# Startup path of a two-layer attention and mixture-of-experts kernel: finer input loads, weight preparation moved into the first pipelined phase, and shifted emission points

A Trainium2 kernel in raw Bass, reviewed for correctness before it was run.

## The reference

~~~python
import numpy as np
import jax
import jax.numpy as jnp
def _softmax(x, axis=-1):
    return jax.nn.softmax(x, axis=axis)
def _gelu(x):
    return jax.nn.gelu(x, approximate=True)
def _silu(x):
    return jax.nn.silu(x)
def _sigmoid(x):
    return jax.nn.sigmoid(x)
def _layernorm(x, axis=-1, eps=1e-05):
    m = jnp.mean(x, axis=axis, keepdims=True)
    v = jnp.var(x, axis=axis, keepdims=True)
    return (x - m) / jnp.sqrt(v + eps)
def _scatter_add(tgt, idx, src, axis=0):
    return tgt.at[idx].add(src)
def _segment_sum(src, seg, n):
    return jax.ops.segment_sum(src, seg, n)
kernel_name = 'mk_prb_d2_jaxref_r8_26be14'
def setup_inputs(seed: int=0):
    np.random.seed(seed)
    _w = jnp.asarray
    def _L0_attn_setup():
        import jax, jax.numpy as jnp
        import numpy as np
        EMBED_DIM = 128
        NUM_HEADS = 16
        BATCH = 4
        SEQ = 512
        key = jax.random.key(seed)
        ks = jax.random.split(key, 5)
        scale = 0.02
        E = EMBED_DIM
        x = jax.random.normal(ks[0], (BATCH, SEQ, E), dtype=jnp.float32)
        Wq = jax.random.normal(ks[1], (E, E), dtype=jnp.float32) * scale
        Wk = jax.random.normal(ks[2], (E, E), dtype=jnp.float32) * scale
        Wv = jax.random.normal(ks[3], (E, E), dtype=jnp.float32) * scale
        Wo = jax.random.normal(ks[4], (E, E), dtype=jnp.float32) * scale
        z = jnp.zeros((E,), dtype=jnp.float32)
        return {'x': x, 'Wq': Wq, 'bq': z, 'Wk': Wk, 'bk': z, 'Wv': Wv, 'bv': z, 'Wo': Wo, 'bo': z}
    _L0_attn_in = _L0_attn_setup()
    def _L0_ffn_setup():
        import jax, jax.numpy as jnp
        import numpy as np
        HIDDEN = 128
        N_EXPERTS = 8
        TOP_K = 2
        INTER = 176
        N_SHARED = 2
        SCALE = 1.0
        key = jax.random.key(seed)
        ks = jax.random.split(key, 9)
        s_h = 1.0 / np.sqrt(HIDDEN)
        s_i = 1.0 / np.sqrt(INTER)
        x = jax.random.normal(ks[0], (2, 256, HIDDEN), dtype=jnp.float32)
        gate_w = jax.random.uniform(ks[1], (N_EXPERTS, HIDDEN), jnp.float32, -s_h, s_h)
        wg = jax.random.uniform(ks[2], (N_EXPERTS, HIDDEN, INTER), jnp.float32, -s_h, s_h)
        wu = jax.random.uniform(ks[3], (N_EXPERTS, HIDDEN, INTER), jnp.float32, -s_h, s_h)
        wd = jax.random.uniform(ks[4], (N_EXPERTS, INTER, HIDDEN), jnp.float32, -s_i, s_i)
        si = INTER * N_SHARED
        s_si = 1.0 / np.sqrt(si)
        swg = jax.random.uniform(ks[5], (HIDDEN, si), jnp.float32, -s_h, s_h)
        swu = jax.random.uniform(ks[6], (HIDDEN, si), jnp.float32, -s_h, s_h)
        swd = jax.random.uniform(ks[7], (si, HIDDEN), jnp.float32, -s_si, s_si)
        return {'x': x, 'gate_w': gate_w, 'wg': wg, 'wu': wu, 'wd': wd, 'swg': swg, 'swu': swu, 'swd': swd}
    _L0_ffn_in = _L0_ffn_setup()
    def _L1_attn_setup():
        import jax, jax.numpy as jnp
        import numpy as np
        B, N, E, H = (2, 256, 128, 8)
        HID = 128
        D = HID // H
        EPS = 1e-08
        def rms_norm(x, scale):
            rms = jnp.linalg.norm(x, axis=-1, keepdims=True) * x.shape[-1] ** (-0.5)
            return scale * (x / (rms + EPS))
        key = jax.random.key(seed)
        ks = jax.random.split(key, 12)
        s = 0.02
        return {'x': jax.random.normal(ks[0], (B, N, E), jnp.float32), 'Wq': jax.random.normal(ks[1], (HID, E), jnp.float32) * s, 'bq': jnp.zeros((HID,), jnp.float32), 'Wk': jax.random.normal(ks[2], (HID, E), jnp.float32) * s, 'bk': jnp.zeros((HID,), jnp.float32), 'Wv': jax.random.normal(ks[3], (HID, E), jnp.float32) * s, 'bv': jnp.zeros((HID,), jnp.float32), 'Wu': jax.random.normal(ks[4], (HID, E), jnp.float32) * s, 'bu': jnp.zeros((HID,), jnp.float32), 'Wo': jax.random.normal(ks[5], (E, HID), jnp.float32) * s, 'bo': jnp.zeros((E,), jnp.float32), 'scale': jnp.ones((HID,), jnp.float32)}
    _L1_attn_in = _L1_attn_setup()
    def _L1_ffn_setup():
        import jax, jax.numpy as jnp
        import numpy as np
        TOP_K = 2
        key = jax.random.key(seed)
        ks = jax.random.split(key, 5)
        B, T, C, D, E = (2, 256, 128, 512, 8)
        init = 0.02
        return {'x': jax.random.normal(ks[0], (B, T, C), dtype=jnp.float32), 'w_router': jax.random.normal(ks[1], (E, C), dtype=jnp.float32) * init, 'w1': jax.random.normal(ks[2], (E, C, D), dtype=jnp.float32) * init, 'b1': jnp.zeros((E, D), dtype=jnp.float32), 'w2': jax.random.normal(ks[3], (E, D, C), dtype=jnp.float32) * init, 'b2': jnp.zeros((E, C), dtype=jnp.float32)}
    _L1_ffn_in = _L1_ffn_setup()
    _d = {'L0_attn_x': _L0_attn_in['x'], 'L0_attn_Wq': _L0_attn_in['Wq'], 'L0_attn_bq': _L0_attn_in['bq'], 'L0_attn_Wk': _L0_attn_in['Wk'], 'L0_attn_bk': _L0_attn_in['bk'], 'L0_attn_Wv': _L0_attn_in['Wv'], 'L0_attn_bv': _L0_attn_in['bv'], 'L0_attn_Wo': _L0_attn_in['Wo'], 'L0_attn_bo': _L0_attn_in['bo'], 'L0_ffn_gate_w': _L0_ffn_in['gate_w'], 'L0_ffn_wg': _L0_ffn_in['wg'], 'L0_ffn_wu': _L0_ffn_in['wu'], 'L0_ffn_wd': _L0_ffn_in['wd'], 'L0_ffn_swg': _L0_ffn_in['swg'], 'L0_ffn_swu': _L0_ffn_in['swu'], 'L0_ffn_swd': _L0_ffn_in['swd'], 'L1_attn_Wq': _L1_attn_in['Wq'], 'L1_attn_bq': _L1_attn_in['bq'], 'L1_attn_Wk': _L1_attn_in['Wk'], 'L1_attn_bk': _L1_attn_in['bk'], 'L1_attn_Wv': _L1_attn_in['Wv'], 'L1_attn_bv': _L1_attn_in['bv'], 'L1_attn_Wu': _L1_attn_in['Wu'], 'L1_attn_bu': _L1_attn_in['bu'], 'L1_attn_Wo': _L1_attn_in['Wo'], 'L1_attn_bo': _L1_attn_in['bo'], 'L1_attn_scale': _L1_attn_in['scale'], 'L1_ffn_w_router': _L1_ffn_in['w_router'], 'L1_ffn_w1': _L1_ffn_in['w1'], 'L1_ffn_b1': _L1_ffn_in['b1'], 'L1_ffn_w2': _L1_ffn_in['w2'], 'L1_ffn_b2': _L1_ffn_in['b2']}
    _x0 = _d['L0_attn_x']
    _d['L0_attn_x'] = jax.random.normal(jax.random.fold_in(jax.random.key(seed), 1), (32, 256, 128), dtype=_x0.dtype)
    del _x0
    return _d
def reference(L0_attn_x, L0_attn_Wq, L0_attn_bq, L0_attn_Wk, L0_attn_bk, L0_attn_Wv, L0_attn_bv, L0_attn_Wo, L0_attn_bo, L0_ffn_gate_w, L0_ffn_wg, L0_ffn_wu, L0_ffn_wd, L0_ffn_swg, L0_ffn_swu, L0_ffn_swd, L1_attn_Wq, L1_attn_bq, L1_attn_Wk, L1_attn_bk, L1_attn_Wv, L1_attn_bv, L1_attn_Wu, L1_attn_bu, L1_attn_Wo, L1_attn_bo, L1_attn_scale, L1_ffn_w_router, L1_ffn_w1, L1_ffn_b1, L1_ffn_w2, L1_ffn_b2):
    def _L0_attn_ref(x, Wq, bq, Wk, bk, Wv, bv, Wo, bo):
        import jax, jax.numpy as jnp
        import numpy as np
        EMBED_DIM = 128
        NUM_HEADS = 16
        BATCH = 4
        SEQ = 512
        B, S, E = x.shape
        H = NUM_HEADS
        D = E // H
        def proj(W, b):
            return (jnp.einsum('bse,fe->bsf', x, W) + b).reshape(B, S, H, D)
        q = jax.nn.elu(proj(Wq, bq)) + 1.0
        k = jax.nn.elu(proj(Wk, bk)) + 1.0
        v = proj(Wv, bv)
        kv = jnp.einsum('bshd,bshe->bhde', k, v)
        out = jnp.einsum('bshd,bhde->bshe', q, kv).reshape(B, S, E)
        out = jnp.einsum('bse,fe->bsf', out, Wo) + bo
        return out
    def _L0_ffn_ref(x, gate_w, wg, wu, wd, swg, swu, swd):
        import jax, jax.numpy as jnp
        import numpy as np
        HIDDEN = 128
        N_EXPERTS = 8
        TOP_K = 2
        INTER = 176
        N_SHARED = 2
        SCALE = 1.0
        B, S, H = x.shape
        xf = x.reshape(-1, H)
        T = xf.shape[0]
        logits = xf.astype(jnp.float32) @ gate_w.astype(jnp.float32).T
        scores = jax.nn.softmax(logits, axis=-1)
        topw, topi = jax.lax.top_k(scores, TOP_K)
        denom = topw.sum(axis=-1, keepdims=True) + 1e-20
        topw = topw / denom * SCALE
        wdense = jnp.zeros((T, N_EXPERTS), jnp.float32).at[jnp.arange(T)[:, None], topi].set(topw)
        hg = jnp.einsum('th,ehi->eti', xf, wg)
        hu = jnp.einsum('th,ehi->eti', xf, wu)
        eo = jnp.einsum('eti,eih->eth', jax.nn.silu(hg) * hu, wd)
        y = jnp.einsum('te,eth->th', wdense, eo)
        shared = jax.nn.silu(xf @ swg) * (xf @ swu) @ swd
        return (y + shared).reshape(B, S, H)
    def _L1_attn_ref(x, Wq, bq, Wk, bk, Wv, bv, Wu, bu, Wo, bo, scale):
        import jax, jax.numpy as jnp
        import numpy as np
        B, N, E, H = (2, 256, 128, 8)
        HID = 128
        D = HID // H
        EPS = 1e-08
        def rms_norm(x, scale):
            rms = jnp.linalg.norm(x, axis=-1, keepdims=True) * x.shape[-1] ** (-0.5)
            return scale * (x / (rms + EPS))
        n = x.shape[-2]
        q = x @ Wq.T + bq
        u = x @ Wu.T + bu
        k = x @ Wk.T + bk
        v = x @ Wv.T + bv
        u = jax.nn.silu(u)
        v = jax.nn.silu(v)
        to_heads = lambda t: t.reshape(*t.shape[:-1], H, D).swapaxes(-3, -2)
        q, k, v = map(to_heads, (q, k, v))
        q = jax.nn.elu(q)
        k = jax.nn.elu(k)
        mask = jnp.tril(jnp.ones((n, n), q.dtype))
        energy = jnp.einsum('bhnd,bhmd->bhnm', q, k) * mask
        out = jnp.einsum('bhnm,bhmd->bhnd', energy, v)
        out = out.swapaxes(-3, -2).reshape(*x.shape[:-1], HID)
        out = rms_norm(out, scale)
        out = u * out
        return out @ Wo.T + bo
    def _L1_ffn_ref(x, w_router, w1, b1, w2, b2):
        import jax, jax.numpy as jnp
        import numpy as np
        TOP_K = 2
        B, T, C = x.shape
        E = w_router.shape[0]
        xf = x.reshape(B * T, C)
        N = xf.shape[0]
        logits = jnp.einsum('nc,ec->ne', xf, w_router)
        probs = jax.nn.softmax(logits, axis=-1)
        topw, topi = jax.lax.top_k(probs, TOP_K)
        topw = topw / jnp.sum(topw, axis=-1, keepdims=True)
        wdense = jnp.zeros((N, E), dtype=xf.dtype)
        wdense = wdense.at[jnp.arange(N)[:, None], topi].set(topw)
        h = jax.nn.gelu(jnp.einsum('nc,ecd->ned', xf, w1) + b1[None, :, :], approximate=False)
        expert_out = jnp.einsum('ned,edc->nec', h, w2) + b2[None, :, :]
        out = jnp.einsum('ne,nec->nc', wdense, expert_out)
        return out.reshape(B, T, C)
    x = L0_attn_x
    xn = _layernorm(x, axis=-1)
    x = x + _L0_attn_ref(xn, L0_attn_Wq, L0_attn_bq, L0_attn_Wk, L0_attn_bk, L0_attn_Wv, L0_attn_bv, L0_attn_Wo, L0_attn_bo) + _L0_ffn_ref(xn, L0_ffn_gate_w, L0_ffn_wg, L0_ffn_wu, L0_ffn_wd, L0_ffn_swg, L0_ffn_swu, L0_ffn_swd)
    xn = _layernorm(x, axis=-1)
    x = x + _L1_attn_ref(xn, L1_attn_Wq, L1_attn_bq, L1_attn_Wk, L1_attn_bk, L1_attn_Wv, L1_attn_bv, L1_attn_Wu, L1_attn_bu, L1_attn_Wo, L1_attn_bo, L1_attn_scale) + _L1_ffn_ref(xn, L1_ffn_w_router, L1_ffn_w1, L1_ffn_b1, L1_ffn_w2, L1_ffn_b2)
    return x
_drawn_inputs = setup_inputs
def setup_inputs(seed=0):
    import zlib
    import numpy as np
    out = dict(_drawn_inputs(seed))
    spreads = {'L0_attn_bq': (0.0, 0.457),
     'L0_attn_bk': (0.0, 0.286),
     'L0_attn_bv': (0.0, 0.1),
     'L0_attn_bo': (0.0, 2.0),
     'L1_attn_bq': (0.0, 2.0),
     'L1_attn_bk': (0.0, 2.0),
     'L1_attn_bv': (0.0, 2.0),
     'L1_attn_bu': (0.0, 2.0),
     'L1_attn_bo': (0.0, 2.0),
     'L1_attn_scale': (1.0, 0.6),
     'L1_ffn_b1': (0.0, 2.0),
     'L1_ffn_b2': (0.0, 2.0)}
    factors = {'L0_attn_Wk': 2.681,
     'L0_ffn_gate_w': 8.0,
     'L0_ffn_wg': 8.0,
     'L0_ffn_wu': 8.0,
     'L0_ffn_wd': 8.0,
     'L0_ffn_swg': 8.0,
     'L0_ffn_swu': 8.0,
     'L0_ffn_swd': 8.0,
     'L1_attn_Wq': 21.827,
     'L1_attn_Wk': 31.052,
     'L1_attn_Wv': 23.415,
     'L1_attn_Wu': 8.0,
     'L1_attn_Wo': 8.0,
     'L1_ffn_w_router': 8.0,
     'L1_ffn_w1': 8.0,
     'L1_ffn_w2': 8.0}
    for name, (base, spread) in spreads.items():
        noise = np.random.default_rng([zlib.crc32(name.encode()), seed]).standard_normal(out[name].shape)
        drawn = base * np.exp(spread * noise) if base else spread * noise
        out[name] = jnp.asarray(drawn.astype(out[name].dtype))
    for name, factor in factors.items():
        out[name] = (out[name] * factor).astype(out[name].dtype)
    return out
~~~

## The kernel before

This version passed the check below.

Parts that the change does not touch are left out, as marked.

~~~python
from collections import deque
from contextlib import ExitStack
import concourse.bass as bass
import numpy as np
from concourse import mybir
from concourse.alu_op_type import AluOpType as ALU
F32 = mybir.dt.float32
I32 = mybir.dt.int32
BF16 = mybir.dt.bfloat16
ACT = mybir.ActivationFunctionType
AX = mybir.AxisListType.X
P = 128
B, S, C = 32, 256, 128
TOK = B * S
NT = TOK // P
GT = 4
NG = NT // GT
ST = 16
NS = NT // ST
gps = ST // GT
E = 8
K = 2
SLOTS = 512
SUB = SLOTS // P
NTILES = (K * TOK - E) // SLOTS + E
REGION = TOK + SLOTS
DUMMY = E * REGION
NDUMMY = NTILES - K * TOK // SLOTS
ROW = C + 2
TRASH = K * TOK
NPAD = E + NDUMMY
# ... lines 32 to 38 left out
FS = 352
FSC = [(0, 128), (128, 128), (256, 96)]
# ... lines 41 to 44 left out
LN_EPS = 1e-5
RMS_EPS = 1e-8
GATE_EPS = 1e-20
BIG = 3.0e38
# ... lines 49 to 72 left out
class Line:
    def __init__(self, engine, sem):
        self.e, self.sem, self.n, self.met = engine, sem, 0, {}
    def need(self, *marks):
        for sem, n in marks:
            if self.met.get(sem.name, 0) < n:
                self.e.wait_ge(sem, n)
                self.met[sem.name] = n
    def did(self, ins):
        self.n += 1
        ins.then_inc(self.sem, 1)
        return (self.sem, self.n)
class Arrival:
    def __init__(self, sem):
        self.sem, self.n = sem, 0
    def by(self, ins):
        self.n += 16
        ins.then_inc(self.sem, 16)
        return (self.sem, self.n)
    @property
    def all(self):
        return (self.sem, self.n)
class Slot:
    def __init__(self, ap, arrival=None):
        self.ap, self.freed, self.arrival = ap, (), arrival
class Ring:
    def __init__(self, slots):
        self.free = deque(slots)
    def has(self, n):
        return len(self.free) >= n
    def take(self):
# ... lines 104 to 107 left out
class Lane:
# ... lines 109 to 111 left out
    def turn(self):
# ... lines 113 to 118 left out
        return bool(self.works or self.active)
def emit(*lanes, until=None):
    for _ in range(20000):
        going = [lane.turn() for lane in lanes]
        if not any(going) or (until is not None and not (until.works or until.active)):
            return
    raise AssertionError("the lanes wait for each other")
def build(nc, t, out):
    const_np, at = constants()
    with ExitStack() as ctx:
        def sb(name, shape, dt=F32):
            return ctx.enter_context(nc.sbuf_tensor(name, shape, dt))
        def sem(name):
            return ctx.enter_context(nc.semaphore(name))
        pe = Line(nc.tensor, sem("pe_done"))
        dve = Line(nc.vector, sem("dve_done"))
        act = Line(nc.scalar, sem("act_done"))
        pool = Line(nc.gpsimd, sem("pool_done"))
        sp = Line(nc.sync, sem("sp_done"))
        sp_e, act_e, dve_e, pe_e, pool_e = sp.e, act.e, dve.e, pe.e, pool.e
        sent = nc.dram_tensor("sent", (DUMMY + NDUMMY * SLOTS, ROW), F32, kind="Internal").ap()
        padding = nc.dram_tensor("padding", (E * SLOTS, ROW), F32, kind="Internal").ap()
        back = nc.dram_tensor("back", (TRASH + NPAD * SLOTS, C), F32, kind="Internal").ap()
        X = sb("X", [P, NT, C])
# ... lines 143 to 145 left out
        w_attn0 = sb("w_attn0", [P, 4 * C])
        w_attn1 = sb("w_attn1", [P, 5 * C])
        w_shared = sb("w_shared", [P, 2 * FS + 3 * C])
        gates = sb("gates", [P, 2 * E])
        cols = sb("cols", [P, 5])
        bo1 = sb("bo1", [P, C])
        ones_bf = sb("ones_bf", [P, P], BF16)
# ... lines 153 to 160 left out
        banks = [Slot(ctx.enter_context(nc.psum_tensor(f"bank{i}", [P, 512], F32))) for i in range(8)]
        psum = Ring(banks)
        def ring(name, n, shape, dt=F32, dma=False):
            return Ring([Slot(sb(f"{name}{i}", shape, dt), Arrival(sem(f"{name}{i}_dma")) if dma else None)
                         for i in range(n)])
        rows_ring = ring("rows", 2, [P, ST, K, ROW], dma=True)
        big = ring("big", 15, [P, 512])
        stage = ring("stage", 3, [P, max(W0COLS, W1COLS)], dma=True)
        v_heads = ring("v_heads", 3, [P, HEADS32, GT, C])
        brow_slot = stage.free[0]
        brow = brow_slot.ap[0:1, 0:4 * C]
        x_in = t["x"].rearrange("(n p) c -> p n c", p=P)
        x_arrival = [Arrival(sem(f"x{s}_dma")) for s in range(NS)]
        const_arrival = Arrival(sem("const_dma"))
        weight_arrival = Arrival(sem("weight_dma"))
        x_here = []
        def load_x(s):
            a = x_arrival[s]
            for h in range(2):
                j = ST * s + 8 * h
                a.by(sp_e.dma_start(X[:, j:j + 8, :], x_in[:, j:j + 8, :]))
            x_here.append(a.all)
        load_x(0)
        for dst, src in ((consts[:], t["consts"]), (addresses[:], t["addresses"]), (pad_addresses[:], t["pad_addresses"]), (gates[:], t["gates"]),
                         (cols[:], t["cols"]), (brow, t["brow"])):
            const_arrival.by(act_e.dma_start(dst, src))
        consts_here = const_arrival.all
        for dst, src in ((w_attn0[:], t["w_attn0"]), (w_attn1[:], t["w_attn1"]),
                         (w_shared[:], t["w_shared"]), (bo1[:], t["bo1"])):
            weight_arrival.by(act_e.dma_start(dst, src))
        weights_here = weight_arrival.all
        for s in range(1, NS):
            load_x(s)
        dve.did(dve_e.memset(ones_bf[:], 1.0))
        dve.did(dve_e.memset(ones[:], 1.0))
        dve.need(consts_here)
        dve.did(dve_e.tensor_copy(before_bf[:], const("before")))
        dve.did(dve_e.tensor_scalar(bq0p1[:], cols[:, 0:1], 1.0, None, ALU.add))
        F32R = mybir.dt.float32r
        brow_hi, brow_lo, ones_r = sb("brow_hi", [1, 4 * C], F32R), sb("brow_lo", [1, 4 * C], F32R), sb("ones_r", [1, P], F32R)
        m = dve.did(dve_e.tensor_copy(brow_hi[:], brow))
        dve.need(m)
        dve.did(dve_e.tensor_tensor(brow_lo[:], brow, brow_hi[:].bitcast(F32), ALU.subtract))
        brow_slot.freed = (dve.did(dve_e.tensor_scalar(ones_r[:], brow[:, 0:P], 0.0, 1.0, ALU.mult, ALU.add)),)
        dve.need(weights_here)
        wo1s = w_attn1[:, 4 * C:5 * C]
        made = dve.did(dve_e.tensor_scalar(wo1s, w_attn1[:, 4 * C:5 * C], cols[:, 3:4], 0.5, ALU.mult, ALU.mult))
        made = dve.did(dve_e.tensor_scalar(w_shared[:, 2 * FS:], w_shared[:, 2 * FS:], 0.5, None, ALU.mult))
        pe.need(consts_here, weights_here, made)
        act.need(consts_here, weights_here, made)
        pad_arrival = Arrival(sem("pad_dma"))
        pads_slot = rows_ring.free[-1]
        pads = pads_slot.ap[:].rearrange("p t k c -> p (t k) c")[:, 0:E * SUB, :].rearrange("p (n s) c -> p n s c", s=SUB)
        pool.need(pool.did(pool_e.memset(pads, 0.0)), consts_here)
        m = pool.did(pool_e.tensor_copy(pads[:, 0:NDUMMY, :, C].bitcast(I32), pad_addresses[:, E:NPAD, :]))
        sp.need(m)
        m = pad_arrival.by(sp_e.dma_start(sent[DUMMY:DUMMY + NDUMMY * SLOTS, :].rearrange("(n p) c -> p n c", p=P),
                                          pads[:, 0:NDUMMY, :, :].rearrange("p n s c -> p (n s) c")))
        pool.need(m)
        m = pool.did(pool_e.tensor_copy(pads[:, :, :, C].bitcast(I32), pad_addresses[:, 0:E, :]))
        sp.need(m)
        pads_kept = pad_arrival.by(sp_e.dma_start(padding.rearrange("(n p) c -> p n c", p=P), pads.rearrange("p n s c -> p (n s) c")))
        pads_slot.freed = (pads_kept,)
        stats = sb("stats", [P, ST, 6])
# ... lines 225 to 229 left out
            pool.need(pool.did(pool_e.memset(ap[:], e)))
        R8 = [sb(f"route{i}", [P, ST, E]) for i in range(7)]
        choice_bf = sb("choice_bf", [P, ST, E], BF16)
        R1 = [sb(f"gatev{i}", [P, ST]) for i in range(10)]
        slot_i = [sb(f"slot{k}", [P, 2, ST], I32) for k in range(K)]
        scan = [sb(f"scan{i}", [P, 8 + ST, E]) for i in range(2)]
        base = [sb(f"base{i}", [P, E]) for i in range(2)]
        counts_8 = sb("counts_8", [1, 6, 8 + E])
        counts_i = sb("counts_i", [1, 2, E], I32)
        table_i = [sb(f"table_i{n}", [1, 2, NTILES], I32) for n in range(2)]
        starts_i = [sb(f"starts_i{n}", [1, E], I32) for n in range(2)]
        half_bu = sb("half_bu", [P, 1])
        dve.did(dve_e.tensor_scalar(half_bu[:], cols[:, 4:5], 0.5, None, ALU.mult))
        for slot in v_heads.free:
            slot.freed = (pool.did(pool_e.memset(slot.ap[:], 0.0)),)
        for i in range(2):
            scans_zero = dve.did(dve_e.memset(scan[i][:], 0.0))
        counts_zero = dve.did(dve_e.memset(counts_8[:], 0.0))
        dve.need(scans_zero, counts_zero)
        def power(out, v, exponent, v_ready):
            pool.need(*v_ready)
            return pool.did(pool_e.tensor_tensor(out, v, exponents[exponent][:, 0:v.shape[1]], ALU.pow))
        def normalise(layer, s, state):
            while not rows_ring.has(1):
                yield
            rows = state["rows"][s] = rows_ring.take()
            dve.need(*rows.freed)
            act.need(*rows.freed)
            chunks = [(a, a + GT) for a in range(0, ST, GT)] if s == 0 else [(0, ST)]
            for c0, c1 in chunks:
                for j in range(c0, c1):
                    g = s * gps + j // GT
                    while g not in state["X_done"]:
                        yield
                    dve.need(state["X_done"][g])
                    m = dve.did(dve_e.bn_stats(stats[:, j, :], X[:, ST * s + j, :]))
                    if j % GT == GT - 1:
# ... lines 267 to 270 left out
                dve.need(m)
                m = dve.did(dve_e.tensor_scalar(variance[:, c0:c1], moments[:, c0:c1, 1], LN_EPS, None, ALU.add))
                m = power(rstd[:, c0:c1], variance[:, c0:c1], -0.5, (m,))
                yield
                dve.need(m)
                for q in range(c0 // GT, c1 // GT):
                    g = s * gps + q
                    a, b = GT * q, GT * q + GT
                    for j in range(a, b):
                        m = dve.did(dve_e.tensor_scalar(rows.ap[:, j, 0, 0:C], X[:, ST * s + j, :], moments[:, j, 0:1],
                                                        rstd[:, j:j + 1], ALU.subtract, ALU.mult))
                    rows_ready = m
                    act.need(rows_ready)
                    state["copied"][s] = act.did(act_e.activation(rows.ap[:, a:b, 1, 0:C], rows.ap[:, a:b, 0, 0:C], ACT.Copy))
                    yield
                    while not psum.has(1):
                        yield
                    bank = psum.take()
                    pe.need(rows_ready, *bank.freed)
                    for j in range(a, b):
                        m = pe_e.transpose(bank.ap[:, (j - a) * P:(j - a + 1) * P], rows.ap[:, j, 0, 0:C], ident)
                    m = pe.did(m)
                    state["rows_read"][g] = rows_ready
                    yield
                    while layer == 1 and g not in state["xT_free"]:
                        yield
                    act.need(m, *state["xT_free"].get(g, ()))
                    m = act.did(act_e.activation(xT[:, GT * g:GT * g + GT, :].rearrange("p a b -> p (a b)"),
                                                 bank.ap[:], ACT.Copy))
                    psum.give(bank, m)
                    state["xT_ready"][g] = m
                    yield
        def route(layer, s, state):
            rows = state["rows"][s]
            while not psum.has(1):
                yield
            logits = psum.take()
            pe.need(*logits.freed, *(state["xT_ready"][s * gps + q] for q in range(gps)))
            for j in range(ST):
                m = pe_e.matmul(logits.ap[:, j * E:(j + 1) * E], xT[:, ST * s + j, :],
# ... lines 311 to 313 left out
            L = logits.ap[:, 0:ST * E].rearrange("p (a b) -> p a b", b=E)
# ... lines 315 to 326 left out
            v(dve_e.tensor_tensor(tmp, L, over_e(best), ALU.is_equal))
            v(dve_e.tensor_tensor(tmp, tmp, over_j(const("first")), ALU.mult))
            v(dve_e.tensor_reduce(second, tmp, AX, ALU.max))
            yield
            v(dve_e.tensor_tensor(m1, tmp, over_e(second), ALU.is_equal))
            v(dve_e.scalar_tensor_tensor(less, m1, -BIG, L, ALU.mult, ALU.add))
            v(dve_e.tensor_reduce(second, less, AX, ALU.max))
            yield
            v(dve_e.tensor_tensor(tmp, less, over_e(second), ALU.is_equal))
            v(dve_e.tensor_tensor(tmp, tmp, over_j(const("first")), ALU.mult))
            v(dve_e.tensor_reduce(e2, tmp, AX, ALU.max))
            v(dve_e.tensor_tensor(m2, tmp, over_e(e2), ALU.is_equal))
# ... lines 339 to 386 left out
        def send(layer, s, state):
            rows = state["rows"][s]
            pool.need(*state["routed"][s])
            for j in range(ST):
                for k in range(K):
                    m = rows.arrival.by(pool_e.indirect_dma_start(
                        out=sent, out_offset=bass.IndirectOffsetOnAxis(ap=slot_i[k][:, s % 2, j:j + 1], axis=0),
                        in_=rows.ap[:, j, k, :], in_offset=None))
                yield
            state["sent"][s % 2] = m
            rows_ring.give(rows, m)
        def plan(layer, state):
            last = base[NS % 2]
            scratch = stage.take()
            dve.need(*scratch.freed)
# ... lines 402 to 409 left out
            v(dve_e.tensor_tensor(n, last[0:1, :], const("regions")[0:1, :], ALU.subtract))
            v(dve_e.tensor_scalar(counts_i[:, 0, :], n, float(SLOTS - 1), None, ALU.add))
            v(dve_e.tensor_scalar(counts_i[:, 1, :], counts_i[:, 0, :], SLOTS.bit_length() - 1, None,
                                  ALU.logical_shift_right))
            v(dve_e.tensor_copy(nt, counts_i[:, 1, :]))
# ... lines 415 to 422 left out
            v(dve_e.tensor_tensor(past, tiles.unsqueeze(2).to_broadcast(shape),
                                  ends.unsqueeze(1).to_broadcast(shape), ALU.is_ge))
            v(dve_e.tensor_tensor(mine, past, nt.unsqueeze(1).to_broadcast(shape), ALU.mult))
            f = [table_f[:, i, :] for i in range(5)]
            v(dve_e.tensor_reduce(f[0], past, AX, ALU.add))
            v(dve_e.tensor_reduce(f[1], mine, AX, ALU.add))
            v(dve_e.tensor_tensor(f[2], tiles, f[1], ALU.subtract))
            v(dve_e.tensor_scalar(f[3], f[0], float(REGION), None, ALU.mult))
            v(dve_e.scalar_tensor_tensor(f[4], f[2], float(SLOTS), f[3], ALU.mult, ALU.add))
            v(dve_e.tensor_copy(table_i[layer][:, 1, :], f[4]))
            m = v(dve_e.tensor_scalar(table_i[layer][:, 0, :], f[0], float(E - 1), None, ALU.min))
            stage.give(scratch, m)
            sp.need(m, pads_kept)
            for e in range(E):
                r = sp_e.value_load(starts_i[layer][0:1, e:e + 1], min_val=0, max_val=DUMMY - SLOTS)
                pad_arrival.by(sp_e.dma_start(sent[bass.ds(r, SLOTS), :].rearrange("(s p) c -> p s c", p=P),
                                              padding[e * SLOTS:(e + 1) * SLOTS, :].rearrange("(s p) c -> p s c", p=P)))
                yield
        def add_bias(o, a, b):
            pe_e.matmul(o, ones_r[:], brow_hi[:, a:b], start=False, stop=False)
            return pe_e.matmul(o, ones_r[:], brow_lo[:, a:b], start=False, stop=True)
        def attention0(g, state):
            xg = xT[:, GT * g:GT * g + GT, :]
            pe.need(state["xT_ready"][g])
            while not psum.has(3):
                yield
            q_ps = psum.take()
            pe.need(*q_ps.freed)
            m_q = pe.did(pe_e.matmul(q_ps.ap[:], w_attn0[:, 0:C], xg.rearrange("p a b -> p (a b)"), start=True, stop=True))
            kv_ps, m_kv = [], []
            for h in range(2):
                bank = psum.take()
                pe.need(*bank.freed)
                for i in range(2):
                    o = bank.ap[:, 2 * C * i:2 * C * (i + 1)]
                    pe_e.matmul(o, xg[:, 2 * h + i, :], w_attn0[:, C:3 * C], start=True, stop=False)
                    m = add_bias(o, 0, 2 * C)
                kv_ps.append(bank)
                m_kv.append(pe.did(m))
            yield
            while not big.has(5):
                yield
            q, q_e = big.take(), big.take()
            act.need(m_q, *q_e.freed)
            m = act.did(act_e.activation(q_e.ap[:], q_ps.ap[:], ACT.Exp, bias=cols[:, 0:1]))
            dve.need(m)
            m = dve.did(dve_e.tensor_scalar(q_e.ap[:], q_e.ap[:], 1.0, None, ALU.min))
            dve.need(m, *q.freed)
            q_ready = dve.did(dve_e.scalar_tensor_tensor(q.ap[:], q_ps.ap[:], bq0p1[:], q_e.ap[:], ALU.add, ALU.max))
# ... lines 472 to 475 left out
            for h in range(2):
# ... lines 477 to 479 left out
                    return s.ap[:, c0:c1].rearrange("p (a b) -> p a b", b=C)
                act.need(m_kv[h], *k_e.freed)
                m = act.did(act_e.activation(half(k_e), src[:, :, 0:C], ACT.Exp))
                act.need(*v.freed)
                v_ready.append(act.did(act_e.activation(half(v), src[:, :, C:2 * C], ACT.Copy)))
                dve.need(m)
                m = dve.did(dve_e.tensor_scalar(half(k_e), half(k_e), 1.0, None, ALU.min))
                dve.need(m, v_ready[h], *k.freed)
                k_ready.append(dve.did(dve_e.scalar_tensor_tensor(half(k), src[:, :, 0:C], 1.0, half(k_e), ALU.add, ALU.max)))
                psum.give(kv_ps[h], k_ready[h])
            big.give(k_e, *k_ready)
            yield
            while not psum.has(1):
                yield
            kv_bank = psum.take()
            pe.need(*kv_bank.freed)
            for h in range(2):
                pe.need(k_ready[h], v_ready[h])
                for i in range(2):
                    sl = slice((2 * h + i) * C, (2 * h + i + 1) * C)
                    m = pe_e.matmul(kv_bank.ap[:, h * P:(h + 1) * P], v.ap[:, sl], k.ap[:, sl], start=(i == 0), stop=(i == 1))
            m = pe.did(m)
            big.give(k, m)
            big.give(v, m)
            while not big.has(1):
                yield
            kvT = big.take()
            dve.need(m, *kvT.freed)
            m = dve.did(dve_e.tensor_tensor(kvT.ap[:, 0:2 * P].rearrange("p (a b) -> p a b", b=P),
                                            kv_bank.ap[:, 0:2 * P].rearrange("p (a b) -> p a b", b=P),
                                            const("heads0").unsqueeze(1).to_broadcast([P, 2, P]), ALU.mult))
            psum.give(kv_bank, m)
            yield
            while not psum.has(1):
                yield
            mix_bank = psum.take()
            pe.need(m, *mix_bank.freed)
            for h in range(2):
                m = pe_e.matmul(mix_bank.ap[:, h * C:(h + 1) * C], kvT.ap[:, h * P:(h + 1) * P], w_attn0[:, 3 * C:4 * C],
                                start=True, stop=True)
            m = pe.did(m)
            big.give(kvT, m)
            while not big.has(1):
                yield
            mix = big.take()
# ... lines 525 to 527 left out
            yield
            while not psum.has(1):
                yield
            y = psum.take()
# ... lines 532 to 534 left out
                pe_e.matmul(o, q.ap[:, i * P:(i + 1) * P], mix.ap[:, (i // 2) * C:(i // 2 + 1) * C], start=True, stop=False)
                m = add_bias(o, 2 * C, 3 * C)
            m = pe.did(m)
            big.give(q, m)
            big.give(mix, m)
            xr = X[:, GT * g:GT * g + GT, :].rearrange("p a b -> p (a b)")
            dve.need(m, state["rows_read"][g])
            m = dve.did(dve_e.tensor_tensor(xr, xr, y.ap[:], ALU.add))
            psum.give(y, m)
            state["X_after"][g] = m
        def shared(g, state):
            xg = xT[:, GT * g:GT * g + GT, :].rearrange("p a b -> p (a b)")
            pe.need(state["xT_ready"][g])
            h = []
            for c0, n in FSC:
                while not (psum.has(2) and big.has(2)):
                    yield
                gate, up = psum.take(), psum.take()
                pe.need(*gate.freed)
                m_g = pe.did(pe_e.matmul(gate.ap[0:n, :], w_shared[:, c0:c0 + n], xg, start=True, stop=True))
                pe.need(*up.freed)
                m_u = pe.did(pe_e.matmul(up.ap[0:n, :], w_shared[:, FS + c0:FS + c0 + n], xg, start=True, stop=True))
                s, hc = big.take(), big.take()
                act.need(m_g, *s.freed)
                m = act.did(act_e.activation(s.ap[0:n, :], gate.ap[0:n, :], ACT.Tanh, scale=0.5))
                yield
                dve.need(m)
                m = dve.did(dve_e.scalar_tensor_tensor(s.ap[0:n, :], s.ap[0:n, :], 1.0, gate.ap[0:n, :], ALU.add, ALU.mult))
                psum.give(gate, m)
                dve.need(m, m_u, *hc.freed)
                m = dve.did(dve_e.tensor_tensor(hc.ap[0:n, :], s.ap[0:n, :], up.ap[0:n, :], ALU.mult))
                psum.give(up, m)
                big.give(s, m)
                h.append((hc, m, n))
                yield
            state["xT_free"][g] = (m_u,)
            while not psum.has(1):
                yield
            y = psum.take()
            pe.need(*y.freed, *(m for _, m, _ in h))
            for i in range(GT):
                for c, (hc, _, n) in enumerate(h):
                    m = pe_e.matmul(y.ap[:, i * C:(i + 1) * C], hc.ap[0:n, i * P:(i + 1) * P],
                                    w_shared[0:n, 2 * FS + c * C:2 * FS + (c + 1) * C], start=(c == 0), stop=(c == 2))
            m = pe.did(m)
            for hc, _, _ in h:
                big.give(hc, m)
            xr = X[:, GT * g:GT * g + GT, :].rearrange("p a b -> p (a b)")
            while g not in state["X_after"]:
                yield
            dve.need(m, state["X_after"][g])
            m = dve.did(dve_e.tensor_tensor(xr, xr, y.ap[:], ALU.add))
# ... lines 587 to 591 left out
        def fetch(layer, n, state):
            while not (stage.has(1) and tile_in.has(1)):
                yield
            w, r = stage.take(), tile_in.take()
            if n == 0:
                sp.need(*state["sent"], pad_arrival.all)
            ncols = (W0COLS, W1COLS)[layer]
            e = sp_e.value_load(table_i[layer][0:1, 0, n:n + 1], min_val=0, max_val=E - 1)
            first = sp_e.value_load(table_i[layer][0:1, 1, n:n + 1], min_val=0, max_val=DUMMY + (NDUMMY - 1) * SLOTS)
            sp.need(*r.freed)
            r_here = r.arrival.by(sp_e.dma_start(
                r.ap[:], sent[bass.ds(first, SLOTS), :].rearrange("(s p) c -> p s c", p=P)))
            sp.need(*w.freed)
            w_here = w.arrival.by(sp_e.dma_start(
                w.ap[:, 0:ncols], t[f"experts{layer}"][bass.ds(e, 1), :, :].rearrange("a p n -> p (a n)")))
            state["fetched"][n] = (w, r, w_here, r_here)
        def expert_tile(layer, n, state):
            w, r, w_here, r_here = state["fetched"][n]
            while not (psum.has(1) and big.has(1)):
                yield
            bank = psum.take()
# ... lines 613 to 619 left out
            if layer == 0:
                x_ready = act.did(act_e.activation(x.ap[:], bank.ap[:], ACT.Copy))
            else:
                x_ready = dve.did(dve_e.tensor_copy(x.ap[:], bank.ap[:]))
            psum.give(bank, x_ready)
# ... lines 625 to 726 left out
        def attention1(g, state):
# ... lines 728 to 859 left out
            for h in range(2):
                for j in range(H1 // HEADS32):
                    while not (psum.has(1) and big.has(1)):
                        yield
                    pending.append((h, j, *energies(h, j)))
                    if h == 0 and j == 0:
                        pe.need(kv_ready, *att_bank.freed)
                        for b in range(2):
# ... lines 868 to 880 left out
            v_heads.give(v, m)
            while not (big.has(2) and sums.has(1) and psum.has(1)):
                yield
            sq, uo, ss, bank = big.take(), big.take(), sums.take(), psum.take()
            dve.need(att_done, u_ready, *uo.freed)
            uo_ready = dve.did(dve_e.tensor_tensor(uo.ap[:], att_bank.ap[:], u.ap[:], ALU.mult))
            act.need(uo_ready, *sq.freed)
            m_sq = act.did(act_e.activation(sq.ap[:], att_bank.ap[:], ACT.Square))
            psum.give(att_bank, uo_ready, m_sq)
            big.give(u, uo_ready)
            yield
            xr = X[:, GT * g:GT * g + GT, :]
            pool.need(state["X_done"][g], state["rows_read"][g])
            biased = pool.did(pool_e.tensor_tensor(xr, xr, bo1[:].unsqueeze(1).to_broadcast([P, GT, C]), ALU.add))
            pe.need(m_sq, *bank.freed)
# ... lines 896 to 901 left out
            m = dve.did(dve_e.tensor_copy(tot, bank.ap[:, 0:GT]))
            psum.give(bank, m)
            m = power(ss.ap[:, 0, :], tot, 0.5, (m, *ss.freed))
            yield
            dve.need(m)
            m = dve.did(dve_e.tensor_scalar(ss.ap[:, 1, :], ss.ap[:, 0, :], float(C) ** -0.5, RMS_EPS, ALU.mult, ALU.add))
            dve.need(m)
            inv_ready = dve.did(dve_e.reciprocal(ss.ap[:, 5, :], ss.ap[:, 1, :]))
            yield
            while not psum.has(1):
                yield
            y = psum.take()
            pe.need(uo_ready, *y.freed)
            for i in range(GT):
                m = pe_e.matmul(y.ap[:, i * C:(i + 1) * C], uo.ap[:, i * P:(i + 1) * P], wo1s, start=True, stop=True)
            m_y = pe.did(m)
            big.give(uo, m_y)
            dve.need(m_y, inv_ready, biased)
            for i in range(GT):
                m = dve.did(dve_e.scalar_tensor_tensor(X[:, GT * g + i, :], y.ap[:, i * C:(i + 1) * C], ss.ap[:, 5, i:i + 1],
                                                       X[:, GT * g + i, :], ALU.mult, ALU.add))
            psum.give(y, m)
            sums.give(ss, m)
            state["X_after"][g] = m
        small2 = ring("small2", 5, [P, 2 * P])
        sums = ring("sums", 3, [P, 6, GT])
        loan_arrivals = {}
        def lend(src, dst, width, split=None, dma=None):
            loans = []
            while src.has(1):
                slot = src.take()
                whole = slot.ap[:]
# ... lines 934 to 936 left out
                for i in range(whole.shape[1] // width):
                    ap = whole[:, i * width:(i + 1) * width]
                    parts.append(Slot(ap.rearrange("p (s c) -> p s c", s=split) if split else ap))
                    if dma:
                        name = f"{dma}{len(loans)}_{i}_dma"
                        if name not in loan_arrivals:
                            loan_arrivals[name] = Arrival(sem(name))
                        parts[-1].arrival = loan_arrivals[name]
                    parts[-1].freed = slot.freed
                    dst.free.append(parts[-1])
                loans.append((slot, parts))
            return src, dst, loans
        def reclaim(src, dst, loans):
# ... lines 950 to 955 left out
        def lend_to_experts():
            kept = rows_ring.take()
            loans = [lend(rows_ring, stage, max(W0COLS, W1COLS), dma="lent_stage")]
            rows_ring.free.append(kept)
            loans.append(lend(rows_ring, tile_in, SUB * ROW, SUB, dma="lent_tile"))
            return loans
        def new_state(**kw):
            return {"rows": {}, "rows_read": {}, "copied": {}, "routed": {}, "xT_ready": {}, "xT_free": {}, "X_done": {},
                    "X_after": {}, "X_last": {}, "sent": [None, None], "fetched": {}} | kw
        def when(d, *keys):
            return lambda: all(x in d for x in keys)
        def always():
            return True
        def lanes_of(layer, L, attention, attention_depth):
            return [
                Lane([(when(L["xT_ready"], g), attention(g, L)) for g in range(NG)], attention_depth, 2),
                Lane([(always, normalise(layer, s, L)) for s in range(NS)], 1),
                Lane([(when(L["xT_ready"], *range(s * gps, (s + 1) * gps)), route(layer, s, L)) for s in range(NS)], 1),
                Lane([(when(L["routed"], s), send(layer, s, L)) for s in range(NS)], 1),
            ]
        def fetches(layer, L):
            return Lane([(always, fetch(layer, n, L)) for n in range(NTILES)], 1)
        def experts(layer, L, gap):
            return Lane([(when(L["fetched"], n), expert_tile(layer, n, L)) for n in range(NTILES)], 3, gap, young_first=True)
        L0 = new_state(X_done={g: x_here[g // gps] for g in range(NG)})
        loans = lend_to_attention()
        late, early = 3, 3
        emit(*lanes_of(0, L0, attention0, 3),
             Lane([(when(L0["xT_ready"], g), shared(g, L0)) for g in range(NG - late - early)], 1, 4))
        for loan in loans:
            reclaim(*loan)
        loans = lend_to_experts()
        planned = Lane([(always, plan(0, L0))], 1)
        early_shared = Lane([(always, shared(g, L0)) for g in range(NG - late - early, NG - late)], 1)
        emit(planned, early_shared, fetches_0 := fetches(0, L0), until=early_shared)
        emit(planned, fetches_0, experts(0, L0, 2))
        for loan in loans[::-1]:
            reclaim(*loan)
        loans = lend_to_attention()
        L1 = new_state(xT_free=L0["xT_free"], X_before=L0["X_last"])
        emit(Lane([(always, shared(g, L0)) for g in range(NG - late, NG)], 1),
             Lane([(always, collect(g, L1)) for g in range(NG)], 2, 2),
             *lanes_of(1, L1, attention1, 3))
        for loan in loans:
            reclaim(*loan)
        loans = lend_to_experts()
        planned, fetches_1 = Lane([(always, plan(1, L1))], 1), fetches(1, L1)
        emit(planned, fetches_1, experts(1, L1, 3))
        out_arrival = Arrival(sem("out_dma"))
        y_out = out.rearrange("(n p) c -> p n c", p=P)
        L2 = new_state(X_before=L1["X_after"])
        def finish(g, state):
            yield from collect(g, state)
            act.need(state["X_done"][g])
            out_arrival.by(act_e.dma_start(y_out[:, GT * g:GT * g + GT, :], X[:, GT * g:GT * g + GT, :]))
        emit(Lane([(always, finish(g, L2)) for g in range(NG)], 2))
        act.need(out_arrival.all)
def kernel(**inputs):
    import concourse.bacc as bacc
# ... lines 1015 to 1024 left out
    b1 = i["L1_ffn_b1"].reshape(E, NC1, P).transpose(0, 2, 1)
    b2 = np.broadcast_to(i["L1_ffn_b2"][:, None, :], (E, P, C))
    experts1 = np.concatenate([i["L1_ffn_w1"], w2, b1, b2], axis=2)
    swd = padded_rows(i["L0_ffn_swd"], 3 * P)
    arrays = {
# ... lines 1030 to 1033 left out
        "gates": np.concatenate([i["L0_ffn_gate_w"].T, i["L1_ffn_w_router"].T], axis=1),
        "cols": np.stack([i["L0_attn_bq"], i["L1_attn_bq"], i["L1_attn_bk"], i["L1_attn_scale"], i["L1_attn_bu"]], axis=1),
        "brow": np.concatenate([i["L0_attn_bk"], i["L0_attn_bv"], i["L0_attn_bo"], i["L1_attn_bv"]])[None, :],
        "w_attn0": np.concatenate([i[f"L0_attn_W{n}"].T for n in "qkvo"], axis=1),
# ... lines 1038 to 1045 left out
    for name, a in arrays.items():
        a = np.ascontiguousarray(a)
        feed[f"in_{name}"] = a
        t[name] = nc.dram_tensor(f"in_{name}", a.shape, mybir.dt.from_np(a.dtype), kind="ExternalInput").ap()
    out = nc.dram_tensor("out", (TOK, C), F32, kind="ExternalOutput").ap()
# ... lines 1051 to 1054 left out
~~~

## The change

The change shortens the time before the first compute. Input X arrives in 16 loads of four token tiles, and each of the first four groups has its own semaphore, so normalisation can start after the first small load. The waits for the attention and shared-expert weights move from the kernel's head to their first users. The in-place scaling of `wo1s` and the shared down projection, and the making of `half_bu`, become a small lane that runs beside the others. A few extra `yield`s spread dependent steps so that other lanes' work fills the gaps.

~~~diff
--- before.py
+++ after.py
@@ -169,18 +169,17 @@
         v_heads = ring("v_heads", 3, [P, HEADS32, GT, C])
         brow_slot = stage.free[0]
         brow = brow_slot.ap[0:1, 0:4 * C]
         x_in = t["x"].rearrange("(n p) c -> p n c", p=P)
-        x_arrival = [Arrival(sem(f"x{s}_dma")) for s in range(NS)]
+        x_arrival = [Arrival(sem(f"x{i}_dma")) for i in range(gps + NS - 1)]
         const_arrival = Arrival(sem("const_dma"))
         weight_arrival = Arrival(sem("weight_dma"))
         x_here = []
         def load_x(s):
-            a = x_arrival[s]
-            for h in range(2):
-                j = ST * s + 8 * h
-                a.by(sp_e.dma_start(X[:, j:j + 8, :], x_in[:, j:j + 8, :]))
-            x_here.append(a.all)
+            for g in range(gps * s, gps * (s + 1)):
+                a = x_arrival[g if s == 0 else gps + s - 1]
+                a.by(sp_e.dma_start(X[:, GT * g:GT * (g + 1), :], x_in[:, GT * g:GT * (g + 1), :]))
+                x_here.append(a)
         load_x(0)
         for dst, src in ((consts[:], t["consts"]), (addresses[:], t["addresses"]), (pad_addresses[:], t["pad_addresses"]), (gates[:], t["gates"]),
                          (cols[:], t["cols"]), (brow, t["brow"])):
             const_arrival.by(act_e.dma_start(dst, src))
@@ -201,14 +200,10 @@
         m = dve.did(dve_e.tensor_copy(brow_hi[:], brow))
         dve.need(m)
         dve.did(dve_e.tensor_tensor(brow_lo[:], brow, brow_hi[:].bitcast(F32), ALU.subtract))
         brow_slot.freed = (dve.did(dve_e.tensor_scalar(ones_r[:], brow[:, 0:P], 0.0, 1.0, ALU.mult, ALU.add)),)
-        dve.need(weights_here)
-        wo1s = w_attn1[:, 4 * C:5 * C]
-        made = dve.did(dve_e.tensor_scalar(wo1s, w_attn1[:, 4 * C:5 * C], cols[:, 3:4], 0.5, ALU.mult, ALU.mult))
-        made = dve.did(dve_e.tensor_scalar(w_shared[:, 2 * FS:], w_shared[:, 2 * FS:], 0.5, None, ALU.mult))
-        pe.need(consts_here, weights_here, made)
-        act.need(consts_here, weights_here, made)
+        pe.need(consts_here)
+        act.need(consts_here)
         pad_arrival = Arrival(sem("pad_dma"))
         pads_slot = rows_ring.free[-1]
         pads = pads_slot.ap[:].rearrange("p t k c -> p (t k) c")[:, 0:E * SUB, :].rearrange("p (n s) c -> p n s c", s=SUB)
         pool.need(pool.did(pool_e.memset(pads, 0.0)), consts_here)
@@ -238,9 +233,8 @@
         counts_i = sb("counts_i", [1, 2, E], I32)
         table_i = [sb(f"table_i{n}", [1, 2, NTILES], I32) for n in range(2)]
         starts_i = [sb(f"starts_i{n}", [1, E], I32) for n in range(2)]
         half_bu = sb("half_bu", [P, 1])
-        dve.did(dve_e.tensor_scalar(half_bu[:], cols[:, 4:5], 0.5, None, ALU.mult))
         for slot in v_heads.free:
             slot.freed = (pool.did(pool_e.memset(slot.ap[:], 0.0)),)
         for i in range(2):
             scans_zero = dve.did(dve_e.memset(scan[i][:], 0.0))
@@ -281,8 +275,9 @@
                                                         rstd[:, j:j + 1], ALU.subtract, ALU.mult))
                     rows_ready = m
                     act.need(rows_ready)
                     state["copied"][s] = act.did(act_e.activation(rows.ap[:, a:b, 1, 0:C], rows.ap[:, a:b, 0, 0:C], ACT.Copy))
+                    yield
                     yield
                     while not psum.has(1):
                         yield
                     bank = psum.take()
@@ -442,9 +437,9 @@
             pe_e.matmul(o, ones_r[:], brow_hi[:, a:b], start=False, stop=False)
             return pe_e.matmul(o, ones_r[:], brow_lo[:, a:b], start=False, stop=True)
         def attention0(g, state):
             xg = xT[:, GT * g:GT * g + GT, :]
-            pe.need(state["xT_ready"][g])
+            pe.need(state["xT_ready"][g], weights_here)
             while not psum.has(3):
                 yield
             q_ps = psum.take()
             pe.need(*q_ps.freed)
@@ -488,8 +483,9 @@
                 k_ready.append(dve.did(dve_e.scalar_tensor_tensor(half(k), src[:, :, 0:C], 1.0, half(k_e), ALU.add, ALU.max)))
                 psum.give(kv_ps[h], k_ready[h])
             big.give(k_e, *k_ready)
             yield
+            yield
             while not psum.has(1):
                 yield
             kv_bank = psum.take()
             pe.need(*kv_bank.freed)
@@ -508,8 +504,9 @@
             m = dve.did(dve_e.tensor_tensor(kvT.ap[:, 0:2 * P].rearrange("p (a b) -> p a b", b=P),
                                             kv_bank.ap[:, 0:2 * P].rearrange("p (a b) -> p a b", b=P),
                                             const("heads0").unsqueeze(1).to_broadcast([P, 2, P]), ALU.mult))
             psum.give(kv_bank, m)
+            yield
             yield
             while not psum.has(1):
                 yield
             mix_bank = psum.take()
@@ -543,9 +540,9 @@
             psum.give(y, m)
             state["X_after"][g] = m
         def shared(g, state):
             xg = xT[:, GT * g:GT * g + GT, :].rearrange("p a b -> p (a b)")
-            pe.need(state["xT_ready"][g])
+            pe.need(state["xT_ready"][g], weights_here)
             h = []
             for c0, n in FSC:
                 while not (psum.has(2) and big.has(2)):
                     yield
@@ -567,12 +564,13 @@
                 big.give(s, m)
                 h.append((hc, m, n))
                 yield
             state["xT_free"][g] = (m_u,)
-            while not psum.has(1):
+            yield
+            while not (psum.has(1) and "made" in weights):
                 yield
             y = psum.take()
-            pe.need(*y.freed, *(m for _, m, _ in h))
+            pe.need(weights["made"], *y.freed, *(m for _, m, _ in h))
             for i in range(GT):
                 for c, (hc, _, n) in enumerate(h):
                     m = pe_e.matmul(y.ap[:, i * C:(i + 1) * C], hc.ap[0:n, i * P:(i + 1) * P],
                                     w_shared[0:n, 2 * FS + c * C:2 * FS + (c + 1) * C], start=(c == 0), stop=(c == 2))
@@ -910,9 +908,9 @@
             yield
             while not psum.has(1):
                 yield
             y = psum.take()
-            pe.need(uo_ready, *y.freed)
+            pe.need(uo_ready, weights["made"], *y.freed)
             for i in range(GT):
                 m = pe_e.matmul(y.ap[:, i * C:(i + 1) * C], uo.ap[:, i * P:(i + 1) * P], wo1s, start=True, stop=True)
             m_y = pe.did(m)
             big.give(uo, m_y)
@@ -965,8 +963,18 @@
         def when(d, *keys):
             return lambda: all(x in d for x in keys)
         def always():
             return True
+        wo1s = w_attn1[:, 4 * C:5 * C]
+        weights = {}
+        def prepare_weights():
+            yield
+            yield
+            dve.need(weights_here)
+            dve.did(dve_e.tensor_scalar(wo1s, wo1s, cols[:, 3:4], 0.5, ALU.mult, ALU.mult))
+            weights["made"] = dve.did(dve_e.tensor_scalar(w_shared[:, 2 * FS:], w_shared[:, 2 * FS:], 0.5, None, ALU.mult))
+            half_bu_made = dve.did(dve_e.tensor_scalar(half_bu[:], cols[:, 4:5], 0.5, None, ALU.mult))
+            act.need(half_bu_made)
         def lanes_of(layer, L, attention, attention_depth):
             return [
                 Lane([(when(L["xT_ready"], g), attention(g, L)) for g in range(NG)], attention_depth, 2),
                 Lane([(always, normalise(layer, s, L)) for s in range(NS)], 1),
@@ -976,12 +984,13 @@
         def fetches(layer, L):
             return Lane([(always, fetch(layer, n, L)) for n in range(NTILES)], 1)
         def experts(layer, L, gap):
             return Lane([(when(L["fetched"], n), expert_tile(layer, n, L)) for n in range(NTILES)], 3, gap, young_first=True)
-        L0 = new_state(X_done={g: x_here[g // gps] for g in range(NG)})
+        L0 = new_state(X_done={g: x_here[g].all for g in range(NG)})
         loans = lend_to_attention()
         late, early = 3, 3
         emit(*lanes_of(0, L0, attention0, 3),
+             Lane([(always, prepare_weights())], 1),
              Lane([(when(L0["xT_ready"], g), shared(g, L0)) for g in range(NG - late - early)], 1, 4))
         for loan in loans:
             reclaim(*loan)
         loans = lend_to_experts()
~~~

## The check

The check is the build for the chip, then a run in the instruction-level simulator with its race detector on. The run must end, and the outputs must be finite and agree with the reference within bounds. The ways it can end:

A. it passes
B. a data race: two accesses to the same memory (SBUF, PSUM or DRAM) that nothing orders, a PSUM bank conflict among them
C. a semaphore race: a wait that different increments can meet, or an increment or clear that is not ordered with a wait and can change what the wait sees
D. deadlock or hang: instructions wait on each other for ever, whether the build finds the cycle, the simulator stops, or the run times out
E. NaN or inf turns up in an output or on the way
F. wrong values: finite, but they differ from the reference by more than the check allows
G. a read of memory that was never written or still holds another tile's data, or an access out of bounds
H. the build refuses the kernel: no space, an operand or instruction that the hardware rules do not allow, or a check of the builder such as low-precision accumulation
I. the chip stops the program with an error

## The review, before the run

Sizes: NT = 64, GT = 4, NG = 16, ST = 16, NS = 4, gps = 4.

**X loads.** There are `gps + NS - 1` = 7 semaphores. Super-block 0 uses indices 0 to 3, one DMA each, total 16. Super-blocks 1 to 3 use indices 4, 5 and 6, four DMAs each, total 64. `x_here` gets one entry per group in order, so `x_here[g]` is right for g = 0..15. `.all` is read when `L0` is made, after every load was issued, so each wait is for the full 16 or 64. No partial count is awaited on a shared semaphore, which is the hazard the Trainium skill's "DMA: Bandwidth & Descriptors" page describes. The slice `X[:, GT*g:GT*(g+1), :]` matches the `bn_stats` reads behind `dve.need(state["X_done"][g])`.

**What the removed `pe.need(..., made)` also covered.** It ordered PE behind `ones_bf`, `before_bf`, `brow_hi`, `brow_lo` and `ones_r`. PE now waits on `rows_ready` in `normalise` before any transpose. That is a later count on the same DVE semaphore, and attention0(g) and route are emitted only after `xT_ready`. So `add_bias` is still ordered. `ident` and `gates` come under `consts_here`, which stays.

**weights_here.**
- PE waits in both `attention0` and `shared` before the first matmul on `w_attn0` or `w_shared`.
- `w_attn1` is read in layer 1, later on the same PE stream.
- Pool reads `bo1` in attention1 behind layer 1's `rows_read[g]`, a DVE mark. DVE passed `dve.need(weights_here)` in `prepare_weights` long before that, so the ordering carries over.

**In-place scaling.** `wo1s` and `w_shared[:, 2*FS:]` are written by DVE after `weights_here`. Their visible PE readers, the down projection in `shared` and the last matmul of attention1, wait on `weights["made"]`. That mark comes after both writes on DVE. The gate and up matmuls read columns below 2·FS, which are disjoint. Each scaling happens once.

**half_bu.** It is now made after `cols` has arrived, and `act.need(half_bu_made)` orders ACT. Its use is in layer 1.

**Names.** `wo1s` and `weights` are defined after `shared` and `attention1`, which close over them, but before any generator runs. The first `emit` has no `until`, so `prepare_weights` finishes there and `weights["made"]` exists for attention1 and for the later shared groups.

**Ring slots.** The `brow` slot still carries `freed` from `ones_r`, and the users shown wait on `*freed`. The pads slot is unchanged.

**Deadlock.** Every wait names an instruction already emitted, and each engine's stream is a subsequence of the emission order, so no cycle among engines can form. That leaves the emission loop.
- `shared` may wait for `made` holding three `big` slots and no PSUM bank. The preparing lane needs no slot and ends after two yields.
- The new yields in `normalise`, before `kv_bank`, before `mix_bank` and before `shared`'s `y` all sit where that generator holds no PSUM bank.
- `big` has 15 slots plus any loans. Attention waiting for five holds none of them.
- In layer 1, `normalise` can hold a bank while waiting for `xT_free`. `collect` supplies `X_done` from `X_before`, which is layer 0's `X_last`; that should follow `shared`, though the omitted lines do not show it.

**Plan and fetch.** The SP order does not depend on the added yields; `plan` and `fetch` use neither `big` nor PSUM in the lines shown.

**PSUM conflicts.** ACT and DVE readers of one bank stay ordered: `dve.need(m, v_ready[h], ...)` for kv, exp before DVE for q, and tanh before DVE for gate. No new yield falls between them.

**Numerics, space.** The arithmetic is identical, there is no new SBUF or PSUM, and three semaphores are added.

**Least trust:** the fourth `emit`, where changed interleaving meets attention1's partly unseen slot holding, and any unseen reader that leaned on the old head-of-kernel waits.

Chances: A 89, B 4, C 1, D 3, E 0.5, F 1, G 0.5, H 0.8, I 0.2.
Forecast: A.

## The result

The version passed the check.

## Which parts matter

Each of these was run through the same check:

- the change without its part at lines 205 to 242 (from `dve.need(weights_here)`) of the kernel before: gave wrong values ("output 0 (32, 256, 128): relative error 3.241e-01 (under 2e-2 is asked for); farthest at (1, 18, 57): -161.81895446777344 for -346.25286865234375")
- the change without its part at lines 571 to 914 (from `while not psum.has(1):`) of the kernel before: passed the check

## Why

**One in-place scaling per weight.** This is the place where a run decides. `wo1s` and `w_shared[:, 2 * FS:]` are overwritten by DVE with a scaled copy of themselves, so the scaling must run exactly once. The change adds it to `prepare_weights` and removes it from the head of the kernel.

The run that kept the head's part, lines 205 to 242 of the kernel before, gave wrong values with relative error 3.241e-01. In that version both copies execute. The shared down projection is multiplied by 0.5 twice, giving 0.25. `wo1s` gets `cols[:, 3:4]` and 0.5 twice, so the scale is squared and the factor is again 0.25. Everything is ordered, so finite wrong numbers are what one expects. `half_bu` is also made twice there, but from `cols` into another tile, so repeating it does no harm.

**PE after the scaling.** The change adds `pe.need(weights["made"], *y.freed, ...)` in `shared` and `pe.need(uo_ready, weights["made"], *y.freed)` in `attention1`. The run without its part at lines 571 to 914 passed, so these waits are not what holds the check up.

The code offers a reason. The same `pe.need` in `shared` waits for the marks of `hc`, and `attention1` waits for `uo_ready`. Both are counts on `dve_done`, the semaphore that also carries `made`. If the scaling is emitted earlier on DVE, the higher count covers it.

For `attention1` this is certain, since the first `emit` has no `until` and `prepare_weights` ends in it. For `shared`, `normalise` yields four times in the lines shown before it first sets `xT_ready`, while `prepare_weights` yields twice before it emits. `Lane.turn` is left out, so one step per turn is an inference. The added waits, and the test `"made" in weights`, state the need outright, so that it would survive a different emission order.

**Weights before their first matmul.** `pe.need(state["xT_ready"][g], weights_here)` stands in both `attention0` and `shared`. Without it, no line shown makes PE itself wait for the weight DMA; a wait on a DVE mark later than `dve.need(weights_here)`, or on an ACT mark later than `act.need(half_bu_made)`, would cover it, but the first group's `rows_ready` may be emitted before that. Dropping it was not run.

**Constants made by DVE.** The head's `made` also put PE behind `brow_hi`, `brow_lo`, `ones_r` and `ones_bf`. PE now meets `rows_ready` in `normalise` first. That is a later count on `dve_done`, because those writes are emitted before any lane runs.

**X loads.** There are seven arrivals. Four take one DMA each and are awaited at 16; three take four DMAs each and are awaited at 64. `x_here.append(a)` stores the object, and `.all` is read only when `L0` is made, after every load is issued. Storing `a.all` inside the loop would have left marks of 16, 32 and 48 on a semaphore with four DMAs in flight. Those values can be reached before the named DMA has landed. Not run.

**half_bu.** DVE writes it, then `act.need(half_bu_made)` orders ACT before layer 1 is emitted.

**Lane waits.** In code order, `shared` comes to its wait for `"made"` after filling three `hc` slots of `big`. `prepare_weights`, which sets the key, takes no slot and no bank and sits in the same `emit`. It can therefore always finish.

**Not settled.** The new `yield`s and the X-load split were not tested separately; the run without lines 571 to 914 dropped the `yield` in `shared` together with the waits. The version's pass covers one emission order.

## On a chip

A simulator pass does not show how the loads, and the GpSimd and VectorE work beside them, are timed on a chip, nor whether startup got shorter; nothing shown measures either. The hazard of a partial count on a shared DMA semaphore, described on the Trainium skill's page "DMA: Bandwidth & Descriptors", is avoided by the code itself, since every X wait is for the full 16 or 64.

## The review in hindsight

The forecast was right. The deciding step was short: "Each scaling happens once." The run with the head's scaling kept shows that this was the numerical point on which the change turned.

The semaphore count for the X loads was worked out in full, 16 and 64 against one and four DMAs, and closed that suspicion properly.

One point was left unsaid, though the step itself was right. The review rested the safety of the scaled weights on the readers that "wait on `weights["made"]`". The run without those waits passed. The same argument the review used for `rows_ready`, "a later count on the same DVE semaphore", applies to the `hc` marks and to `uo_ready`. Applying it there would have shown the explicit wait in `attention1` to be a second guard, and suggested the same for `shared`. The omission did not change the forecast.

## What to carry to other kernels

When an in-place weight transform is moved, check that the old copy is gone: running it twice can be perfectly ordered, as it was here, so a race detector need not object; here the comparison with the reference showed it. When a wait at the head of a kernel is removed, list everything it covered and look, for each item and each engine that reads it, for a wait before the first use: for example a later count on the producing engine's completion semaphore, a later mark of another engine that itself waited for the item, or a new wait. When several DMAs are issued on one semaphore with no wait between them, check that the wait is for the full sum of them, since by the skill's DMA page a smaller count can be met before a given DMA has landed.
